# Pre-layernorm ReLU, graph aggregation, linear layer, ReLU and residual add

A Trainium2 kernel in raw Bass, and a series of changes to it. Each change is traced through the code, then its result is given.

The kernel sums 32 node tiles of 128 rows into PSUM for each of four groups of 1,024 output nodes, using two sets of four banks in turn. In group 0 the vector, scalar and GPSIMD engines normalise the tiles, starting two ahead of use, and the sync queue keeps each result in `h_store`, from which the scalar engine stages it for groups 1 to 3. Each `adj`, `h`, aggregate and weight operand is split into a rounded fp32r part and its remainder, and the tensor engine adds three products of these parts. Tiles move through rings of `U` = 4 slots, and counting semaphores such as `s_hi`, `s_lo`, `s_hhi`, `s_hlo` and `s_pe` order writers and readers. The product with the weights follows each group's sums, and bias, ReLU and the residual are applied before the store.

## The reference

~~~python
import numpy as np
import jax
import jax.numpy as jnp
def _softmax(x, axis=-1):
    return jax.nn.softmax(x, axis=axis)
def _gelu(x):
    return jax.nn.gelu(x, approximate=True)
def _silu(x):
    return jax.nn.silu(x)
def _sigmoid(x):
    return jax.nn.sigmoid(x)
def _layernorm(x, axis=-1, eps=1e-05):
    m = jnp.mean(x, axis=axis, keepdims=True)
    v = jnp.var(x, axis=axis, keepdims=True)
    return (x - m) / jnp.sqrt(v + eps)
def _scatter_add(tgt, idx, src, axis=0):
    return tgt.at[idx].add(src)
def _segment_sum(src, seg, n):
    return jax.ops.segment_sum(src, seg, n)
kernel_name = 'mk_adj_preln_d1_adj_r2_21d00f'
def setup_inputs(seed: int=0):
    np.random.seed(seed)
    _w = jnp.asarray
    def _rec_inputs():
        import jax
        import jax.numpy as jnp
        _gk = jax.random.key(seed)
        x = -0.0002928 + 1 * jax.random.normal(jax.random.fold_in(_gk, 1), (4096, 256), jnp.float32)
        _a = jax.random.bernoulli(jax.random.fold_in(_gk, 2), 0.000488281, (4096, 4096))
        _a = jnp.logical_or(_a, jnp.swapaxes(_a, -1, -2))
        _a = jnp.logical_or(_a, jnp.eye(4096, dtype=bool))
        _af = _a.astype(jnp.float32)
        _af = _af * jax.random.uniform(jax.random.fold_in(_gk, 3), (4096, 4096), jnp.float32, 0.05, 1)
        adj = _af
        return (x, adj)
    x, adj = _rec_inputs()
    def _L0_gnn_setup():
        import jax, jax.numpy as jnp
        import numpy as np
        N_NODES = 4096
        DIM = 256
        key = jax.random.key(seed)
        k1, k2, k3, k4 = jax.random.split(key, 4)
        x = jax.random.normal(k1, (N_NODES, DIM), dtype=jnp.float32)
        adj = jax.random.uniform(k2, (N_NODES, N_NODES), dtype=jnp.float32)
        bound = 1.0 / np.sqrt(DIM)
        W = jax.random.uniform(k3, (DIM, DIM), minval=-bound, maxval=bound, dtype=jnp.float32)
        b = jax.random.uniform(k4, (DIM,), minval=-bound, maxval=bound, dtype=jnp.float32)
        return {'x': x, 'adj': adj, 'W': W, 'b': b}
    _L0_gnn_all = _L0_gnn_setup()
    _L0_gnn_in = {k: v for k, v in _L0_gnn_all.items() if k in ('W', 'b')}
    del _L0_gnn_all
    return {'x': x, 'adj': adj, 'L0_gnn_W': _L0_gnn_in['W'], 'L0_gnn_b': _L0_gnn_in['b']}
def reference(x, adj, L0_gnn_W, L0_gnn_b):
    import jax
    import jax.numpy as jnp
    def _L0_gnn_ref(x, adj, W, b):
        import jax, jax.numpy as jnp
        import numpy as np
        N_NODES = 4096
        DIM = 256
        agg = jnp.matmul(adj, x)
        out = jnp.matmul(agg, W.T) + b
        return jax.nn.relu(out)
    h = jnp.maximum(_layernorm(x, axis=-1), 0.0)
    x = x + _L0_gnn_ref(h, adj, L0_gnn_W, L0_gnn_b)
    return x
_drawn_inputs = setup_inputs
def setup_inputs(seed=0):
    import zlib
    import numpy as np
    out = dict(_drawn_inputs(seed))
    spreads = {}
    factors = {'L0_gnn_b': 2.722}
    for name, (base, spread) in spreads.items():
        noise = np.random.default_rng([zlib.crc32(name.encode()), seed]).standard_normal(out[name].shape)
        drawn = base * np.exp(spread * noise) if base else spread * noise
        out[name] = jnp.asarray(drawn.astype(out[name].dtype))
    for name, factor in factors.items():
        out[name] = (out[name] * factor).astype(out[name].dtype)
    return out
~~~

## The kernel

This version passes the check below.

~~~python
import concourse.bass as bass
from concourse import mybir
from contextlib import ExitStack
P = 128
def bass_preln_gnn_residual(
    nc: bass.Bass,
    x: bass.AP,
    x_t: bass.AP,
    adj_t: bass.AP,
    w_t: bass.AP,
    b_cols: bass.AP,
    out_t: bass.AP,
):
    fp32 = mybir.dt.float32
    fp32r = mybir.dt.float32r
    ALU = mybir.AluOpType
    ACT = mybir.ActivationFunctionType
    N, D = x.shape
    TILES = N // P
    KB = D // P
    BANK = 512
    CHUNKS = 2
    GW = CHUNKS * BANK
    GROUPS = N // GW
    LAST = GROUPS - 1
    SUMS = KB * CHUNKS
    U = 4
    QUADS = TILES // U
    AHEAD = 2
    EPS = 1e-5
    WARM_UP = 12
    x_v = x.rearrange("(p t) d -> p t d", t=TILES)
    adj_v = adj_t.rearrange("(p t) i -> p t i", t=TILES)
    xt_v = x_t.rearrange("(o p) i -> p o i", p=P)
    out_v = out_t.rearrange("(o p) i -> p o i", p=P)
    wt_v = w_t.rearrange("(k p) o -> p k o", p=P)
    ctx = ExitStack()
    with ctx:
        def sb(name, shape, dt=fp32):
            return ctx.enter_context(nc.sbuf_tensor(name, shape, dt))
        def sem(name):
            return ctx.enter_context(nc.semaphore(name))
        x_sb = sb("x_sb", [P, TILES, D])
        w_sb = sb("w_sb", [P, KB, D])
        w_hi = sb("w_hi", [P, KB, D], fp32r)
        w_lo = sb("w_lo", [P, KB, D], fp32r)
        b_sb = sb("b_sb", [P, KB])
        minus_half = sb("minus_half", [P, 1])
        eps_d = sb("eps_d", [P, 1])
        total = sb("total", [P, U])
        neg_mean = sb("neg_mean", [P, U])
        squares = sb("squares", [P, U, D])
        square_sum = sb("square_sum", [P, U])
        var_d = sb("var_d", [P, U])
        rstd = sb("rstd", [P, U])
        warm = sb("warm", [P, BANK], mybir.dt.bfloat16)
        centred = sb("centred", [P, U, D])
        h_ring = sb("h_ring", [P, U, 2, D], fp32r)
        h_store = sb("h_store", [P, TILES, 2, D])
        adj_in = sb("adj_in", [P, U, GW])
        adj_hi = sb("adj_hi", [P, U, GW], fp32r)
        adj_lo = sb("adj_lo", [P, U, GW], fp32r)
        agg_hi = sb("agg_hi", [P, KB, GW], fp32r)
        agg_lo = sb("agg_lo", [P, KB, GW], fp32r)
        xt_sb = sb("xt_sb", [P, KB, GW])
        out_sb = sb("out_sb", [P, KB, GW])
        banks = [ctx.enter_context(nc.psum_tensor(f"bank{i}", [P, BANK], fp32)) for i in range(2 * SUMS)]
        s_w = sem("w_landed")
        s_b = sem("b_landed")
        s_x0 = sem("first_x_landed")
        s_x = sem("x_landed")
        s_adj = [sem(f"adj_landed{i}") for i in range(U)]
        s_xt = sem("xt_landed")
        s_const = sem("constants_ready")
        s_warm = sem("warm_ready")
        s_whi = sem("w_hi_made")
        s_wlo = sem("w_lo_made")
        s_total = sem("total_made")
        s_mean = sem("neg_mean_made")
        s_square = sem("square_sum_made")
        s_var = sem("var_d_made")
        s_rstd = sem("rstd_made")
        s_centred = sem("centred_made")
        s_hhi = sem("h_hi_made")
        s_hlo = sem("h_lo_made")
        s_hst = [sem(f"h_stored{k}") for k in range(U)]
        s_hring = sem("h_staged")
        s_hi = sem("adj_hi_made")
        s_lo = sem("adj_lo_made")
        s_pe = sem("tiles_summed")
        s_chunk = sem("last_group_chunks_summed")
        s_ahi = sem("agg_hi_made")
        s_alo = sem("agg_lo_made")
        s_prod = sem("w_products_done")
        s_relu = sem("relu_made")
        s_sum = sem("residual_added")
        s_out = sem("out_stored")
        s_last = [sem(f"out_stored_last{i}") for i in range(SUMS)]
        block = ctx.enter_context(nc.Block())
        def bank(g, block_, c):
            return banks[(g % 2) * SUMS + c * KB + block_]
        GROUP_BANKS = [(c, kb) for c in range(CHUNKS) for kb in range(KB)]
        def chunk(c):
            return slice(c * BANK, (c + 1) * BANK)
        @block.sync
        def _(sp):
            def load_x(q, tiles):
                at = bass.ds(q * U + AHEAD, tiles)
                sp.dma_start(x_sb[:, at, :], x_v[:, at, :]).then_inc(s_x, 16)
            def load_adj(g, q, k, fresh):
                if not fresh:
                    sp.wait_ge(s_hi, g * TILES + (q - 1) * U + k + 1)
                    sp.wait_ge(s_lo, g * TILES + (q - 1) * U + k + 1)
                sp.dma_start(adj_in[:, k, :], adj_v[:, bass.ds(q * U + k, 1), g * GW:(g + 1) * GW]
                             ).then_inc(s_adj[k], 16)
            def keep_h(q, k):
                sp.wait_ge(s_hlo, q * U + k + 1)
                sp.dma_start(h_store[:, bass.ds(q * U + k, 1), :, :], h_ring[:, k, :, :].bitcast(fp32)).then_inc(s_hst[k], 16)
            def quad0(q, x_tiles):
                sp.wait_ge(s_x, 16 * q)
                load_x(q, x_tiles)
                for k in range(U):
                    load_adj(0, q, k, False)
                    keep_h(q - 1, k)
            sp.dma_start(x_sb[:, 0:AHEAD, :], x_v[:, 0:AHEAD, :]).then_inc(s_x0, 16)
            load_adj(0, 0, 0, True)
            load_x(0, U)
            for k in range(1, U):
                load_adj(0, 0, k, True)
            with sp.Fori(1, QUADS - 1) as q:
                quad0(q, U)
            quad0(QUADS - 1, U - AHEAD)
            for k in range(U):
                load_adj(1, 0, k, False)
                keep_h(QUADS - 1, k)
            for g in range(1, GROUPS):
                with sp.Fori(1 if g == 1 else 0, QUADS) as q:
                    for k in range(U):
                        load_adj(g, q, k, False)
            for i, (c, o) in enumerate(GROUP_BANKS):
                sp.wait_ge(s_sum, LAST * SUMS + i + 1)
                at = LAST * GW + c * BANK
                sp.dma_start(out_v[:, o, at:at + BANK], out_sb[:, o, chunk(c)]).then_inc(s_last[i], 16)
            for s in s_last:
                sp.wait_ge(s, 16)
            sp.wait_ge(s_out, 16 * LAST)
        @block.gpsimd
        def _(pool):
            nc.gpsimd.memset(minus_half[:], -0.5).then_inc(s_const, 1)
            nc.gpsimd.memset(eps_d[:], D * EPS).then_inc(s_const, 1)
            pool.dma_start(w_sb[:], wt_v).then_inc(s_w, 16)
            pool.dma_start(b_sb[:], b_cols).then_inc(s_b, 16)
            pool.wait_ge(s_const, 2)
            def root(t, k, fresh):
                pool.wait_ge(s_square, t + 1)
                nc.gpsimd.tensor_tensor(var_d[:, k:k + 1], square_sum[:, k:k + 1], eps_d[:],
                                        ALU.add).then_inc(s_var, 1)
                pool.wait_ge(s_var, t + 1)
                if not fresh:
                    pool.wait_ge(s_hlo, t - U + 1)
                nc.gpsimd.tensor_tensor(rstd[:, k:k + 1], var_d[:, k:k + 1], minus_half[:],
                                        ALU.pow).then_inc(s_rstd, 1)
            for t in range(AHEAD):
                root(t, t, True)
            for k in range(U):
                root(k + AHEAD, (k + AHEAD) % U, k + AHEAD < U)
            with pool.Fori(1, QUADS - 1) as q:
                for k in range(U):
                    root(q * U + k + AHEAD, (k + AHEAD) % U, False)
            for t in range(TILES - U + AHEAD, TILES):
                root(t, t % U, False)
            pool.dma_start(xt_sb[:], xt_v[:, :, 0:GW]).then_inc(s_xt, 16)
            for g in range(LAST):
                pool.wait_ge(s_sum, (g + 1) * SUMS)
                pool.dma_start(out_v[:, :, g * GW:(g + 1) * GW], out_sb[:]).then_inc(s_out, 16)
                pool.dma_start(xt_sb[:], xt_v[:, :, (g + 1) * GW:(g + 2) * GW]).then_inc(s_xt, 16)
        @block.vector
        def _(dve):
            def adj_rest(g, q, k):
                dve.wait_ge(s_hi, g * TILES + q * U + k + 1)
                nc.vector.tensor_tensor(adj_lo[:, k, :], adj_in[:, k, :], adj_hi[:, k, :].bitcast(fp32),
                                        ALU.subtract).then_inc(s_lo, 1)
            def add_up(t, k):
                nc.vector.reduce_sum(total[:, k:k + 1], x_sb[:, bass.ds(t, 1), :],
                                     mybir.AxisListType.XY).then_inc(s_total, 1)
            def centre(t, k, fresh):
                dve.wait_ge(s_total, t + 1)
                if not fresh:
                    dve.wait_ge(s_square, t - U + 1)
                nc.vector.tensor_scalar(neg_mean[:, k:k + 1], total[:, k:k + 1], -1.0 / D, None,
                                        ALU.mult).then_inc(s_mean, 1)
                dve.wait_ge(s_mean, t + 1)
                nc.vector.tensor_scalar(centred[:, k, :], x_sb[:, bass.ds(t, 1), :],
                                        neg_mean[:, k:k + 1], 0.0, ALU.add, ALU.max
                                        ).then_inc(s_centred, 1)
            def h_rest(t, k):
                dve.wait_ge(s_hhi, t + 1)
                nc.vector.scalar_tensor_tensor(out=h_ring[:, k, 1, :], in0=centred[:, k, :],
                                               scalar=rstd[:, k:k + 1],
                                               in1=h_ring[:, k, 0, :].bitcast(fp32),
                                               op0=ALU.mult, op1=ALU.subtract).then_inc(s_hlo, 1)
            def quad0(q, first, last):
                for k in range(U):
                    t = q * U + k
                    ka = (k + AHEAD) % U
                    ahead = not (last and k + AHEAD >= U)
                    adj_rest(0, q, k)
                    if ahead:
                        if k == 0:
                            dve.wait_ge(s_x, 16 * (q + 1))
                        add_up(t + AHEAD, ka)
                    h_rest(t, k)
                    if ahead:
                        centre(t + AHEAD, ka, first and k + AHEAD < U)
            nc.vector.memset(warm[:], 0.0).then_inc(s_warm, 1)
            dve.wait_ge(s_x0, 16)
            for t in range(AHEAD):
                add_up(t, t)
                centre(t, t, True)
            quad0(0, True, False)
            with dve.Fori(1, QUADS - 1) as q:
                quad0(q, False, False)
            quad0(QUADS - 1, False, True)
            dve.wait_ge(s_whi, 1)
            nc.vector.scalar_tensor_tensor(out=w_lo[:], in0=w_sb[:], scalar=D ** 0.5,
                                           in1=w_hi[:].bitcast(fp32),
                                           op0=ALU.mult, op1=ALU.subtract).then_inc(s_wlo, 1)
            def sums_rest(g):
                for i, (c, kb) in enumerate(GROUP_BANKS):
                    dve.wait_ge(s_ahi, g * SUMS + i + 1)
                    nc.vector.tensor_tensor(agg_lo[:, kb, chunk(c)], bank(g, kb, c)[:],
                                            agg_hi[:, kb, chunk(c)].bitcast(fp32),
                                            ALU.subtract).then_inc(s_alo, 1)
            def add_residual(g):
                dve.wait_ge(s_xt, 16 * (g + 1))
                for i, (c, o) in enumerate(GROUP_BANKS):
                    dve.wait_ge(s_relu, g * SUMS + i + 1)
                    nc.vector.tensor_tensor(out_sb[:, o, chunk(c)], out_sb[:, o, chunk(c)],
                                            xt_sb[:, o, chunk(c)], ALU.add).then_inc(s_sum, 1)
            for g in range(1, GROUPS):
                for k in range(U):
                    adj_rest(g, 0, k)
                sums_rest(g - 1)
                for k in range(U):
                    adj_rest(g, 1, k)
                add_residual(g - 1)
                with dve.Fori(2, QUADS) as q:
                    for k in range(U):
                        adj_rest(g, q, k)
            sums_rest(LAST)
            add_residual(LAST)
        @block.scalar
        def _(act):
            def adj_rounded(g, q, k, fresh):
                n = g * TILES + q * U + k
                act.wait_ge(s_adj[k], 16 * (g * QUADS + q + 1))
                if not fresh:
                    act.wait_ge(s_pe, n - U + 1)
                nc.scalar.activation(adj_hi[:, k, :], adj_in[:, k, :], ACT.Copy).then_inc(s_hi, 1)
            def square_up(t, k, fresh):
                act.wait_ge(s_mean, t + 1)
                if not fresh:
                    act.wait_ge(s_rstd, t - U + 1)
                nc.scalar.activation(squares[:, k, :], x_sb[:, bass.ds(t, 1), :], ACT.Square,
                                     bias=neg_mean[:, k:k + 1], accum_out=square_sum[:, k:k + 1]
                                     ).then_inc(s_square, 1)
            def h_rounded(q, k, fresh):
                t = q * U + k
                act.wait_ge(s_rstd, t + 1)
                if not fresh:
                    act.wait_ge(s_pe, t - U + 1)
                    act.wait_ge(s_hst[k], 16 * q)
                act.wait_ge(s_centred, t + 1)
                nc.scalar.activation(h_ring[:, k, 0, :], centred[:, k, :],
                                     ACT.Copy, scale=rstd[:, k:k + 1]).then_inc(s_hhi, 1)
            def stage_h(q, k, fresh):
                if fresh:
                    act.wait_ge(s_hst[k], 16 * QUADS)
                nc.scalar.activation(h_ring[:, k, :, :], h_store[:, bass.ds(q * U + k, 1), :, :],
                                     ACT.Copy).then_inc(s_hring, 1)
            def quad0(q, first, last):
                for k in range(U):
                    adj_rounded(0, q, k, first)
                    h_rounded(q, k, first)
                    if not (last and k + 1 == U):
                        square_up(q * U + k + 1, (k + 1) % U, first and k + 1 < U)
            square_up(0, 0, True)
            quad0(0, True, False)
            with act.Fori(1, QUADS - 1) as q:
                quad0(q, False, False)
            quad0(QUADS - 1, False, True)
            act.wait_ge(s_w, 16)
            nc.scalar.activation(w_hi[:], w_sb[:], ACT.Copy, scale=D ** 0.5).then_inc(s_whi, 1)
            def sums_rounded(g):
                if g >= 1:
                    act.wait_ge(s_prod, g * SUMS)
                if g < LAST:
                    act.wait_ge(s_pe, (g + 1) * TILES)
                for i, (c, kb) in enumerate(GROUP_BANKS):
                    if g == LAST:
                        act.wait_ge(s_chunk, c + 1)
                    nc.scalar.activation(agg_hi[:, kb, chunk(c)], bank(g, kb, c)[:], ACT.Copy
                                         ).then_inc(s_ahi, 1)
            def relu_out(g):
                if g >= 1:
                    act.wait_ge(s_out, 16 * g)
                for i, (c, o) in enumerate(GROUP_BANKS):
                    act.wait_ge(s_prod, g * SUMS + i + 1)
                    nc.scalar.activation(out_sb[:, o, chunk(c)], bank(g, o, c)[:],
                                         ACT.Relu, bias=b_sb[:, o:o + 1]).then_inc(s_relu, 1)
            def quad(g, q, fresh):
                for k in range(U):
                    adj_rounded(g, q, k, False)
                    stage_h(q, k, fresh)
            act.wait_ge(s_b, 16)
            for g in range(1, GROUPS):
                quad(g, 0, g == 1)
                sums_rounded(g - 1)
                quad(g, 1, False)
                relu_out(g - 1)
                with act.Fori(2, QUADS) as q:
                    quad(g, q, False)
            sums_rounded(LAST)
            relu_out(LAST)
        @block.tensor
        def _(pe):
            PASSES = ((0, 0), (0, 1), (1, 0))
            adj_parts = (adj_hi, adj_lo)
            def sum_chunks(g, q, k, chunks, start, arrived):
                n = g * TILES + q * U + k
                for kb in range(KB):
                    for hp, ap in PASSES:
                        if kb == 0 and not arrived:
                            if (hp, ap) == (0, 0):
                                if g == 0:
                                    pe.wait_ge(s_hhi, n + 1)
                                else:
                                    pe.wait_ge(s_hring, n - TILES + 1)
                                pe.wait_ge(s_hi, n + 1)
                            elif ap == 1:
                                pe.wait_ge(s_lo, n + 1)
                            elif g == 0:
                                pe.wait_ge(s_hlo, n + 1)
                        for c in chunks:
                            last = nc.tensor.matmul(bank(g, kb, c)[:], h_ring[:, k, hp, kb * P:(kb + 1) * P],
                                                    adj_parts[ap][:, k, chunk(c)],
                                                    start=start and (hp, ap) == (0, 0),
                                                    stop=(hp == 1), skip_group_check=True)
                return last
            def quad(g, q, first):
                for k in range(U):
                    sum_chunks(g, q, k, range(CHUNKS), first and k == 0, False).then_inc(s_pe, 1)
            def last_quad():
                for c in range(CHUNKS):
                    for k in range(U):
                        last = sum_chunks(LAST, QUADS - 1, k, [c], False, c > 0)
                    last.then_inc(s_chunk, 1)
            def w_product(g):
                for c in range(CHUNKS):
                    pe.wait_ge(s_alo, g * SUMS + (c + 1) * KB)
                    for o in range(KB):
                        for kb in range(KB):
                            for wp, ap in PASSES:
                                last = nc.tensor.matmul(bank(g, o, c)[:],
                                                        (w_hi, w_lo)[wp][:, kb, o * P:(o + 1) * P],
                                                        (agg_hi, agg_lo)[ap][:, kb, chunk(c)],
                                                        start=(kb == 0 and (wp, ap) == (0, 0)),
                                                        stop=(kb == KB - 1 and wp == 1))
                        last.then_inc(s_prod, 1)
            pe.wait_ge(s_warm, 1)
            for _ in range(WARM_UP):
                nc.tensor.matmul(bank(1, 0, 0)[:], warm[:, 0:P], warm[:], start=True, stop=True)
            quad(0, 0, True)
            with pe.Fori(1, QUADS) as q:
                quad(0, q, False)
            pe.wait_ge(s_wlo, 1)
            for g in range(1, GROUPS):
                if g >= 2:
                    pe.wait_ge(s_relu, (g - 1) * SUMS)
                quad(g, 0, True)
                w_product(g - 1)
                with pe.Fori(1, QUADS if g < LAST else QUADS - 1) as q:
                    quad(g, q, False)
            last_quad()
            w_product(LAST)
def kernel(x, adj, L0_gnn_W, L0_gnn_b):
    import numpy as np
    import concourse.bacc as bacc
    from concourse.bass_utils import run_bass_kernel_spmd
    x, adj, w, b = (np.asarray(a) for a in (x, adj, L0_gnn_W, L0_gnn_b))
    nodes, features = x.shape
    arrays = {
        "x_dram": np.ascontiguousarray(x),
        "x_t_dram": np.ascontiguousarray(x.T),
        "adj_t_dram": np.ascontiguousarray(adj.T),
        "w_t_dram": np.ascontiguousarray(w.T),
        "b_cols_dram": np.ascontiguousarray(b.reshape(features // P, P).T),
    }
    nc = bacc.Bacc("TRN2", target_bir_lowering=False, num_devices=1)
    args = [nc.dram_tensor(name, a.shape, mybir.dt.from_np(a.dtype), kind="ExternalInput").ap()
            for name, a in arrays.items()]
    out_t = nc.dram_tensor("out_t_dram", (features, nodes), mybir.dt.float32, kind="ExternalOutput").ap()
    bass_preln_gnn_residual(nc, *args, out_t)
    r = run_bass_kernel_spmd(nc, [arrays], core_ids=[0])
    return np.ascontiguousarray(r.results[0]["out_t_dram"].T)
~~~

## The check

Each version is built for the chip and then run in the instruction-level simulator with its race detector on. The run must end, and the outputs must be finite and agree with the reference within bounds. A version can fail by a data race (a PSUM bank conflict among them), a semaphore race, a deadlock, NaN or inf, wrong values, a read of memory that it has not written, or a refusal by the build. The simulator fills memory that was never written with NaN and refuses most reads of bytes that still belong to an earlier tile.

## Change 1, to the kernel above

~~~diff
--- before.py
+++ after.py
@@ -28,7 +28,7 @@
     QUADS = TILES // U
     AHEAD = 2
     EPS = 1e-5
-    WARM_UP = 12
+    WARM_UP = 10
     x_v = x.rearrange("(p t) d -> p t d", t=TILES)
     adj_v = adj_t.rearrange("(p t) i -> p t i", t=TILES)
     xt_v = x_t.rearrange("(o p) i -> p o i", p=P)
@@ -49,14 +49,14 @@
         eps_d = sb("eps_d", [P, 1])
         total = sb("total", [P, U])
         neg_mean = sb("neg_mean", [P, U])
-        squares = sb("squares", [P, U, D])
+        squares = sb("squares", [P, D])
         square_sum = sb("square_sum", [P, U])
         var_d = sb("var_d", [P, U])
         rstd = sb("rstd", [P, U])
         warm = sb("warm", [P, BANK], mybir.dt.bfloat16)
         centred = sb("centred", [P, U, D])
         h_ring = sb("h_ring", [P, U, 2, D], fp32r)
-        h_store = sb("h_store", [P, TILES, 2, D])
+        h_store = sb("h_store", [P, TILES, 2, D], fp32r)
         adj_in = sb("adj_in", [P, U, GW])
         adj_hi = sb("adj_hi", [P, U, GW], fp32r)
         adj_lo = sb("adj_lo", [P, U, GW], fp32r)
@@ -115,7 +115,7 @@
                              ).then_inc(s_adj[k], 16)
             def keep_h(q, k):
                 sp.wait_ge(s_hlo, q * U + k + 1)
-                sp.dma_start(h_store[:, bass.ds(q * U + k, 1), :, :], h_ring[:, k, :, :].bitcast(fp32)).then_inc(s_hst[k], 16)
+                sp.dma_start(h_store[:, bass.ds(q * U + k, 1), :, :], h_ring[:, k, :, :]).then_inc(s_hst[k], 16)
             def quad0(q, x_tiles):
                 sp.wait_ge(s_x, 16 * q)
                 load_x(q, x_tiles)
@@ -204,22 +204,23 @@
                     t = q * U + k
                     ka = (k + AHEAD) % U
                     ahead = not (last and k + AHEAD >= U)
+                    if ahead:
+                        add_up(t + AHEAD, ka)
                     adj_rest(0, q, k)
                     if ahead:
-                        if k == 0:
-                            dve.wait_ge(s_x, 16 * (q + 1))
-                        add_up(t + AHEAD, ka)
+                        centre(t + AHEAD, ka, first and k + AHEAD < U)
                     h_rest(t, k)
-                    if ahead:
-                        centre(t + AHEAD, ka, first and k + AHEAD < U)
             nc.vector.memset(warm[:], 0.0).then_inc(s_warm, 1)
             dve.wait_ge(s_x0, 16)
             for t in range(AHEAD):
                 add_up(t, t)
                 centre(t, t, True)
+            dve.wait_ge(s_x, 16)
             quad0(0, True, False)
             with dve.Fori(1, QUADS - 1) as q:
+                dve.wait_ge(s_x, 16 * (q + 1))
                 quad0(q, False, False)
+            dve.wait_ge(s_x, 16 * QUADS)
             quad0(QUADS - 1, False, True)
             dve.wait_ge(s_whi, 1)
             nc.vector.scalar_tensor_tensor(out=w_lo[:], in0=w_sb[:], scalar=D ** 0.5,
@@ -261,7 +262,7 @@
                 act.wait_ge(s_mean, t + 1)
                 if not fresh:
                     act.wait_ge(s_rstd, t - U + 1)
-                nc.scalar.activation(squares[:, k, :], x_sb[:, bass.ds(t, 1), :], ACT.Square,
+                nc.scalar.activation(squares[:], x_sb[:, bass.ds(t, 1), :], ACT.Square,
                                      bias=neg_mean[:, k:k + 1], accum_out=square_sum[:, k:k + 1]
                                      ).then_inc(s_square, 1)
             def h_rounded(q, k, fresh):
@@ -276,15 +277,16 @@
             def stage_h(q, k, fresh):
                 if fresh:
                     act.wait_ge(s_hst[k], 16 * QUADS)
-                nc.scalar.activation(h_ring[:, k, :, :], h_store[:, bass.ds(q * U + k, 1), :, :],
+                nc.scalar.activation(h_ring[:, k, :, :], h_store[:, bass.ds(q * U + k, 1), :, :].bitcast(fp32),
                                      ACT.Copy).then_inc(s_hring, 1)
             def quad0(q, first, last):
                 for k in range(U):
                     adj_rounded(0, q, k, first)
                     h_rounded(q, k, first)
-                    if not (last and k + 1 == U):
-                        square_up(q * U + k + 1, (k + 1) % U, first and k + 1 < U)
-            square_up(0, 0, True)
+                    if not (last and k + AHEAD >= U):
+                        square_up(q * U + k + AHEAD, (k + AHEAD) % U, first and k + AHEAD < U)
+            for t in range(AHEAD):
+                square_up(t, t, True)
             quad0(0, True, False)
             with act.Fori(1, QUADS - 1) as q:
                 quad0(q, False, False)
~~~

The change makes `squares` one `[P, D]` buffer, declares `h_store` as fp32r with the bitcast moved from `keep_h` to `stage_h`, reorders `quad0`, runs `square_up` `AHEAD` tiles ahead and shortens the warm-up. Two things are to be checked: whether successive `square_up` writes to `squares` are ordered, and whether the `keep_h` transfer from `h_ring` into `h_store` is one the sync queue may carry.

`square_up` runs on ScalarE, and every call now writes the same 256 columns of `squares`. For its tile t it waits for `s_mean` at t + 1 and, outside the first calls, `s_rstd` at t - 3. For t = 1 this does not cover the square of tile 0, so no wait orders these two writes. `squares` appears only in its declaration and as this output; the value used later is `square_sum`, which keeps four slots. The contents of `squares` therefore reach no result, and the build comes before any run.

`keep_h` issues its transfer with `sp.dma_start`, so it goes out on SP's hardware descriptor path. Its source `h_ring` is fp32r, and its destination `h_store` is now declared fp32r as well. The Trainium skill's page "DMA: Bandwidth & Descriptors" states that a float32r source is read as float32, so a float32r destination always counts as a cast, and that only GpSimd may issue a casting DMA, enforced at build time. Matching type names do not avoid this. The build refuses the transfer when `quad0` traces `keep_h(q - 1, k)`.

Verdict: the build refuses it.

Result: the version was refused by the build.

~~~text
ValueError: only gpsimd can initiate dmas that cast (dtypes that differ, or float32r to float32r), but attempted to cast in_=AP(tensor=SBTensorHandle(name='h_ring', shape=VecI64([128, 4, 2, 256]), dtype=dt.float32r, base_partition=0, manual_sbuf_range=None, manual_base_name=None, donated_from=None), offset=0, ap=[[2048, 128], [256, 2], [1, 256]], const_val=None, runtime_checks=(), dep_tracking_offset=None) to out=AP(tensor=SBTensorHandle(name='h_store', shape=VecI64([128, 32, 2, 256]), dtype=dt.float32r, base_partition=0, manual_sbuf_range=None, manual_base_name=None, donated_from=None), offset=RuntimeValue(val=BinaryOp(left=RuntimeValue(val=BinaryOp(left=RuntimeValue(val=BinaryOp(left=RuntimeValue(val=RegisterHandles(handles=(RegisterHandle(name="SP_SP___fori_58_i_snap_61", engine=SP),)), min_val=1, max_val=6, guaranteed_mod_val=0, out_of_modulus=1), right=RuntimeValue(val=-1, min_val=-1, max_val=-1, guaranteed_mod_val=0, out_of_modulus=-1), op=add), min_val=0, max_val=5, guaranteed_mod_val=0, out_of_modulus=1), right=RuntimeValue(val=4, min_val=4, max_val=4, guaranteed_mod_val=0, out_of_modulus=4), op=mult), min_val=0, max_val=20, guaranteed_mod_val=0, out_of_modulus=4), right=RuntimeValue(val=512, min_val=512, max_val=512, guaranteed_mod_val=0, out_of_modulus=512), op=mult), m [cut]
[cut]
~~~

## Change 2, to the kernel above

~~~diff
--- before.py
+++ after.py
@@ -328,6 +328,7 @@
             adj_parts = (adj_hi, adj_lo)
             def sum_chunks(g, q, k, chunks, start, arrived):
                 n = g * TILES + q * U + k
+                first = g == 0 and start
                 for kb in range(KB):
                     for hp, ap in PASSES:
                         if kb == 0 and not arrived:
@@ -336,7 +337,8 @@
                                     pe.wait_ge(s_hhi, n + 1)
                                 else:
                                     pe.wait_ge(s_hring, n - TILES + 1)
-                                pe.wait_ge(s_hi, n + 1)
+                                if not first:
+                                    pe.wait_ge(s_hi, n + 1)
                             elif ap == 1:
                                 pe.wait_ge(s_lo, n + 1)
                             elif g == 0:
~~~

The change drops the tensor engine's wait on `s_hi` before the first pass of the very first tile, leaving its wait on `s_hhi`. Two things are to be checked: whether reaching `s_hhi` also orders the write of `adj_hi` by `adj_rounded` before that first matmul, and whether every later pass and tile still waits for the `adj_hi` and `adj_lo` data it reads.

On ScalarE, `quad0(0, True, False)` issues `adj_rounded` for tile 0 and then `h_rounded`. The first writes `adj_hi[:, 0, :]` and raises `s_hi` to 1; the second writes `h_ring[:, 0, 0, :]` and raises `s_hhi` to 1. The Trainium skill's page "PSUM — Partial Sum Buffer" gives ScalarE's queue as strict FIFO and has an increment attached to an engine instruction fire on completion. The increment of `s_hhi` thus follows the 1,024 columns of `adj_hi`, and `pe.wait_ge(s_hhi, n + 1)` with n = 0 holds the first matmul behind both writes.

The new `first` needs g = 0 and `start`, and `quad` passes `first and k == 0` as `start`, so only tile 0 of group 0 qualifies. Tiles 1 to 31 and groups 1 to 3 keep `pe.wait_ge(s_hi, n + 1)`. In tile 0, pass (0, 1) waits for `s_lo` at 1, raised by `adj_rest` after its own wait for `s_hi` at 1. Pass (1, 0) waits for `s_hlo` at 1. The `kb` = 1 passes come after all these waits, so every read is covered.

Verdict: it passes the check.

Result: the version passed the check.

## Change 3, to the kernel above

~~~diff
--- before.py
+++ after.py
@@ -28,7 +28,7 @@
     QUADS = TILES // U
     AHEAD = 2
     EPS = 1e-5
-    WARM_UP = 12
+    WARM_UP = 10
     x_v = x.rearrange("(p t) d -> p t d", t=TILES)
     adj_v = adj_t.rearrange("(p t) i -> p t i", t=TILES)
     xt_v = x_t.rearrange("(o p) i -> p o i", p=P)
@@ -56,7 +56,7 @@
         warm = sb("warm", [P, BANK], mybir.dt.bfloat16)
         centred = sb("centred", [P, U, D])
         h_ring = sb("h_ring", [P, U, 2, D], fp32r)
-        h_store = sb("h_store", [P, TILES, 2, D])
+        h_store = sb("h_store", [P, TILES, 2, D], fp32r)
         adj_in = sb("adj_in", [P, U, GW])
         adj_hi = sb("adj_hi", [P, U, GW], fp32r)
         adj_lo = sb("adj_lo", [P, U, GW], fp32r)
@@ -204,22 +204,23 @@
                     t = q * U + k
                     ka = (k + AHEAD) % U
                     ahead = not (last and k + AHEAD >= U)
+                    if ahead:
+                        add_up(t + AHEAD, ka)
                     adj_rest(0, q, k)
                     if ahead:
-                        if k == 0:
-                            dve.wait_ge(s_x, 16 * (q + 1))
-                        add_up(t + AHEAD, ka)
+                        centre(t + AHEAD, ka, first and k + AHEAD < U)
                     h_rest(t, k)
-                    if ahead:
-                        centre(t + AHEAD, ka, first and k + AHEAD < U)
             nc.vector.memset(warm[:], 0.0).then_inc(s_warm, 1)
             dve.wait_ge(s_x0, 16)
             for t in range(AHEAD):
                 add_up(t, t)
                 centre(t, t, True)
+            dve.wait_ge(s_x, 16)
             quad0(0, True, False)
             with dve.Fori(1, QUADS - 1) as q:
+                dve.wait_ge(s_x, 16 * (q + 1))
                 quad0(q, False, False)
+            dve.wait_ge(s_x, 16 * QUADS)
             quad0(QUADS - 1, False, True)
             dve.wait_ge(s_whi, 1)
             nc.vector.scalar_tensor_tensor(out=w_lo[:], in0=w_sb[:], scalar=D ** 0.5,
@@ -282,9 +283,10 @@
                 for k in range(U):
                     adj_rounded(0, q, k, first)
                     h_rounded(q, k, first)
-                    if not (last and k + 1 == U):
-                        square_up(q * U + k + 1, (k + 1) % U, first and k + 1 < U)
-            square_up(0, 0, True)
+                    if not (last and k + AHEAD >= U):
+                        square_up(q * U + k + AHEAD, (k + AHEAD) % U, first and k + AHEAD < U)
+            for t in range(AHEAD):
+                square_up(t, t, True)
             quad0(0, True, False)
             with act.Fori(1, QUADS - 1) as q:
                 quad0(q, False, False)
~~~

The change declares `h_store` as fp32r while `keep_h` still bitcasts `h_ring` to fp32, reorders `quad0` on the vector engine, runs `square_up` `AHEAD` tiles ahead and shortens the warm-up. Two things are to be checked: whether `centre` overwrites a `centred` slot only after its earlier readers finish, and whether the `keep_h` transfer's source and destination types are ones the sync queue accepts.

Take `centre` of tile 6, called at step t = 4: it writes `centred` slot 2, last filled for tile 2. That slot was read by `h_rounded` of tile 2 on ScalarE and by `h_rest` of tile 2 on VectorE. `h_rest` waited for `s_hhi` at 3, so `h_rounded` had finished. On VectorE, `h_rest` of tile 2 stands before `add_up` of tile 6, and `centre` waits for `s_total` and `s_mean` at 7, both raised by instructions behind that `h_rest` in a strict FIFO queue. The slot is free when it is overwritten.

In `keep_h` the source is `h_ring[:, k, :, :].bitcast(fp32)`, an fp32 operand, while the destination `h_store` is now declared `fp32r`. The transfer starts from `sp`. The Trainium skill's page "DMA: Bandwidth & Descriptors" counts differing types, and any float32r destination, as a cast, and leaves casting transfers to GpSimd alone, checked when the kernel is built. The two types are both four bytes wide, but they differ. The build refuses at the `sp.dma_start` of `keep_h`.

Verdict: the build refuses it.

Result: the version was refused by the build.

~~~text
ValueError: only gpsimd can initiate dmas that cast (dtypes that differ, or float32r to float32r), but attempted to cast in_=AP(tensor=SBTensorHandle(name='h_ring', shape=VecI64([128, 4, 2, 256]), dtype=dt.float32, base_partition=0, manual_sbuf_range=None, manual_base_name=None, donated_from=None), offset=0, ap=[[2048, 128], [256, 2], [1, 256]], const_val=None, runtime_checks=(), dep_tracking_offset=None) to out=AP(tensor=SBTensorHandle(name='h_store', shape=VecI64([128, 32, 2, 256]), dtype=dt.float32r, base_partition=0, manual_sbuf_range=None, manual_base_name=None, donated_from=None), offset=RuntimeValue(val=BinaryOp(left=RuntimeValue(val=BinaryOp(left=RuntimeValue(val=BinaryOp(left=RuntimeValue(val=RegisterHandles(handles=(RegisterHandle(name="SP_SP___fori_58_i_snap_61", engine=SP),)), min_val=1, max_val=6, guaranteed_mod_val=0, out_of_modulus=1), right=RuntimeValue(val=-1, min_val=-1, max_val=-1, guaranteed_mod_val=0, out_of_modulus=-1), op=add), min_val=0, max_val=5, guaranteed_mod_val=0, out_of_modulus=1), right=RuntimeValue(val=4, min_val=4, max_val=4, guaranteed_mod_val=0, out_of_modulus=4), op=mult), min_val=0, max_val=20, guaranteed_mod_val=0, out_of_modulus=4), right=RuntimeValue(val=512, min_val=512, max_val=512, guaranteed_mod_val=0, out_of_modulus=512), op=mult), mi [cut]
[cut]
~~~

## Change 4, to the kernel above

~~~diff
--- before.py
+++ after.py
@@ -28,7 +28,7 @@
     QUADS = TILES // U
     AHEAD = 2
     EPS = 1e-5
-    WARM_UP = 12
+    WARM_UP = 10
     x_v = x.rearrange("(p t) d -> p t d", t=TILES)
     adj_v = adj_t.rearrange("(p t) i -> p t i", t=TILES)
     xt_v = x_t.rearrange("(o p) i -> p o i", p=P)
@@ -204,22 +204,23 @@
                     t = q * U + k
                     ka = (k + AHEAD) % U
                     ahead = not (last and k + AHEAD >= U)
+                    if ahead:
+                        add_up(t + AHEAD, ka)
                     adj_rest(0, q, k)
                     if ahead:
-                        if k == 0:
-                            dve.wait_ge(s_x, 16 * (q + 1))
-                        add_up(t + AHEAD, ka)
+                        centre(t + AHEAD, ka, first and k + AHEAD < U)
                     h_rest(t, k)
-                    if ahead:
-                        centre(t + AHEAD, ka, first and k + AHEAD < U)
             nc.vector.memset(warm[:], 0.0).then_inc(s_warm, 1)
             dve.wait_ge(s_x0, 16)
             for t in range(AHEAD):
                 add_up(t, t)
                 centre(t, t, True)
+            dve.wait_ge(s_x, 16)
             quad0(0, True, False)
             with dve.Fori(1, QUADS - 1) as q:
+                dve.wait_ge(s_x, 16 * (q + 1))
                 quad0(q, False, False)
+            dve.wait_ge(s_x, 16 * QUADS)
             quad0(QUADS - 1, False, True)
             dve.wait_ge(s_whi, 1)
             nc.vector.scalar_tensor_tensor(out=w_lo[:], in0=w_sb[:], scalar=D ** 0.5,
@@ -276,15 +277,16 @@
             def stage_h(q, k, fresh):
                 if fresh:
                     act.wait_ge(s_hst[k], 16 * QUADS)
-                nc.scalar.activation(h_ring[:, k, :, :], h_store[:, bass.ds(q * U + k, 1), :, :],
+                nc.scalar.activation(h_ring[:, k, :, :], h_store[:, bass.ds(q * U + k, 1), :, :].bitcast(fp32),
                                      ACT.Copy).then_inc(s_hring, 1)
             def quad0(q, first, last):
                 for k in range(U):
                     adj_rounded(0, q, k, first)
                     h_rounded(q, k, first)
-                    if not (last and k + 1 == U):
-                        square_up(q * U + k + 1, (k + 1) % U, first and k + 1 < U)
-            square_up(0, 0, True)
+                    if not (last and k + AHEAD >= U):
+                        square_up(q * U + k + AHEAD, (k + AHEAD) % U, first and k + AHEAD < U)
+            for t in range(AHEAD):
+                square_up(t, t, True)
             quad0(0, True, False)
             with act.Fori(1, QUADS - 1) as q:
                 quad0(q, False, False)
~~~

The change moves `add_up` and `centre` earlier in the vector engine's `quad0`, hoists the `s_x` waits, runs `square_up` `AHEAD` tiles ahead, adds a bitcast in `stage_h` and shortens the warm-up. Two things are to be checked: whether `centre` overwrites slots of `centred` and `neg_mean` only after their readers finish, and whether the waits among `square_up`, `centre` and `root` form no cycle.

At step t, `centre` serves tile t + 2 and writes slot (t + 2) % 4, last used by tile t - 2. Its wait on `s_square` stands at t - 1, so `square_up` of tile t - 2 has read `neg_mean`. `h_rest` of tile t - 2, two steps earlier on VectorE's strict FIFO queue, waited for `s_hhi` at t - 1. That means `h_rounded` had read `centred`, and, through its wait on `s_centred`, that the old `centre` had finished. `centre` also waits for `s_total` at t + 3, raised by the `add_up` behind that `h_rest` in the same queue, so `h_rest` has read `centred` too. Both slots are free.

`h_rounded` of tile t needs `root` of tile t, which needs a `square_up` issued two steps before and `h_rest` of tile t - 4. `square_up` of tile t + 2 needs `centre`, which stands before `h_rest` of tile t and behind `adj_rest` of tile t, whose `adj_rounded` is earlier on ScalarE. Every edge points backwards.

The eight `load_x` transfers raise `s_x` to 128, matching the hoisted waits 16, 16 * (q + 1) and 128. Sync reaches `load_x` of quad q after `keep_h` of quad q - 2, so no cycle closes.

Verdict: it passes the check.

Result: the version passed the check.

## Change 5, to the kernel above

~~~diff
--- before.py
+++ after.py
@@ -86,6 +86,7 @@
         s_hst = [sem(f"h_stored{k}") for k in range(U)]
         s_hring = sem("h_staged")
         s_hi = sem("adj_hi_made")
+        s_hi0 = sem("first_adj_hi_chunks_made")
         s_lo = sem("adj_lo_made")
         s_pe = sem("tiles_summed")
         s_chunk = sem("last_group_chunks_summed")
@@ -95,7 +96,7 @@
         s_relu = sem("relu_made")
         s_sum = sem("residual_added")
         s_out = sem("out_stored")
-        s_last = [sem(f"out_stored_last{i}") for i in range(SUMS)]
+        s_last = [sem(f"out_stored_last{i}") for i in range(SUMS + 1)]
         block = ctx.enter_context(nc.Block())
         def bank(g, block_, c):
             return banks[(g % 2) * SUMS + c * KB + block_]
~~~

The change declares a new semaphore `s_hi0` that no engine uses and lengthens the list `s_last` from `SUMS` to `SUMS + 1` semaphores. Two things are to be checked: whether declaring `s_hi0` and the extra `s_last` entry keeps the kernel within its budget of semaphores, and whether every semaphore that the closing loop over `s_last` waits on is raised to 16.

The passing kernel declares 40 semaphores: 28 single ones and three lists of four, `s_adj`, `s_hst` and `s_last`. This version declares 42, below the 256 on the core, of which some are reserved. `s_hi0` appears only in its declaration, so it holds back no engine. The count of semaphores is no obstacle.

`SUMS` is `KB * CHUNKS` = 4, so `s_last` now has entries 0 to 4. The line that raises them is `.then_inc(s_last[i], 16)`, inside `enumerate(GROUP_BANKS)`. `GROUP_BANKS` pairs two chunks with two blocks, which gives i = 0, 1, 2 and 3. Each of those stores waits for `s_sum` at 13 to 16, which `add_residual(LAST)` supplies, so four entries reach 16.

`for s in s_last:` then walks five entries. Sync passes the first four and stops at `sp.wait_ge(s, 16)` on `s_last[4]`, which stays at 0 because the four increments went to other entries. Sync cannot advance to `sp.wait_ge(s_out, 16 * LAST)` or leave its block. The other engines' programs add nothing to that count, so the run cannot end.

Verdict: it deadlocks.

Result: the version deadlocked.

~~~text
DeadlockException: Deadlock detected!
simulate(): machine quiescent with 5 timeline(s) still parked — deadlock:
  The program has branches, so an instruction said to be still to come may never run.
  Core 0: SP is stuck at I-399 (EventSemaphore, just after kernel.py:144): out_stored_last4 (Sem141) is 0 and must be >= 16. Nothing found on this core adds to it.
  Core 0: PL is stuck at I-2177 (EventSemaphore, just after kernel.py:177): barrier_Pool_Activation_PE_DVE_SP_gather (Sem96) is 3 and must be >= 4. SP I-2174 (Drain) would add 1, but comes 2 instructions after I-399, where SP is stuck.
  Core 0: DVE is stuck at I-2173 (EventSemaphore, just after kernel.py:239): barrier_Pool_Activation_PE_DVE_SP_release (Sem97) is 0 and must be >= 1. PL I-2178 (EventSemaphore) would add 4, but comes 1 instruction after I-2177, where PL is stuck.
[cut]
~~~
